# A change to a kernel

A Trainium2 kernel in raw Bass. Each change is traced through the code before it is run; then its result is given, and at the end why.

## The inputs

From the reference program:

~~~python
kernel_name = 'mk_seq_preln_d1_jaxref_r8_a2981b'
_drawn_inputs = setup_inputs
def setup_inputs(seed: int=0):
    np.random.seed(seed)
    _w = jnp.asarray
    def _L0_attn_setup():
        import jax, jax.numpy as jnp
        import numpy as np
        D_K, D_MODEL, NUM_HEADS = (64, 128, 16)
        def _xavier(key, shape):
            fan_in, fan_out = (shape[-2], shape[-1])
            limit = float(np.sqrt(6.0 / (fan_in + fan_out)))
            return jax.random.uniform(key, shape, jnp.float32, -limit, limit)
        key = jax.random.key(seed)
        kx, kq, kk, kv, ko = jax.random.split(key, 5)
        x = jax.random.normal(kx, (2, 256, D_MODEL), dtype=jnp.float32)
        w_q = _xavier(kq, (NUM_HEADS, D_MODEL, D_K))
        w_k = _xavier(kk, (NUM_HEADS, D_MODEL, D_K))
        w_v = _xavier(kv, (NUM_HEADS, D_MODEL, D_K))
        w_o = _xavier(ko, (NUM_HEADS * D_K, D_MODEL))
        return {'x': x, 'w_q': w_q, 'w_k': w_k, 'w_v': w_v, 'w_o': w_o}
    _L0_attn_in = _L0_attn_setup()
    def _L0_ffn_setup():
        import math
        import jax, jax.numpy as jnp
        import numpy as np
        B, S, D, F, E = (8, 256, 128, 512, 8)
        CAPACITY_FACTOR = 1.0
        key = jax.random.key(seed)
        k1, k2, k3, k4 = jax.random.split(key, 4)
        x = jax.random.normal(k1, (B, S, D), dtype=jnp.float32)
        Wr = jax.random.normal(k2, (D, E), dtype=jnp.float32) * (1.0 / math.sqrt(D))
        W1 = jax.random.normal(k3, (E, D, F), dtype=jnp.float32) * (1.0 / math.sqrt(D))
        W2 = jax.random.normal(k4, (E, F, D), dtype=jnp.float32) * (1.0 / math.sqrt(F))
        return {'x': x, 'Wr': Wr, 'W1': W1, 'W2': W2}
    _L0_ffn_in = _L0_ffn_setup()
    _d = {'L0_attn_x': _L0_attn_in['x'], 'L0_attn_w_q': _L0_attn_in['w_q'], 'L0_attn_w_k': _L0_attn_in['w_k'], 'L0_attn_w_v': _L0_attn_in['w_v'], 'L0_attn_w_o': _L0_attn_in['w_o'], 'L0_ffn_Wr': _L0_ffn_in['Wr'], 'L0_ffn_W1': _L0_ffn_in['W1'], 'L0_ffn_W2': _L0_ffn_in['W2']}
    _x0 = _d['L0_attn_x']
    _d['L0_attn_x'] = jax.random.normal(jax.random.fold_in(jax.random.key(seed), 1), (4, 1024, 128), dtype=_x0.dtype)
    del _x0
    return _d
def setup_inputs(seed=0):
    import zlib
    import numpy as np
    out = dict(_drawn_inputs(seed))
    spreads = {}
    factors = {}
    for name, (base, spread) in spreads.items():
        noise = np.random.default_rng([zlib.crc32(name.encode()), seed]).standard_normal(out[name].shape)
        drawn = base * np.exp(spread * noise) if base else spread * noise
        out[name] = jnp.asarray(drawn.astype(out[name].dtype))
    for name, factor in factors.items():
        out[name] = (out[name] * factor).astype(out[name].dtype)
    return out
~~~

## The kernel

This version passes the check below. Parts that the changes do not touch are left out, as marked.

~~~python
from contextlib import ExitStack
import concourse.bass as bass
from concourse import mybir
F32 = mybir.dt.float32
F32R = mybir.dt.float32r
I32 = mybir.dt.int32
U32 = mybir.dt.uint32
BF16 = mybir.dt.bfloat16
ALU = mybir.AluOpType
ACT = mybir.ActivationFunctionType
AX_X = mybir.AxisListType.X
P = 128
# ... lines 13 to 20 stand in the diff
    E, _, F = w_1.shape
    T = B * S
    TT = T // P
    QT = S // P
    KT = S // P
    HT = HALF // P
# ... lines 27 to 31 left out
    ST = CAP // P
    SCALE = 1.0 / float(DK) ** 0.5
    KC = DK + 1
    UNITS = 2 * KT
    assert D == P and 2 * DK == P and 2 * HALF == S and CAP == HALF and PAIRS % 2 == 0 and KT == 8
    x_t = x_in.rearrange("b (n p) d -> b p n d", p=P)
# ... lines 38 to 42 left out
    W = 2 * D + 2
    slots_d = nc.dram_tensor("tokens_by_slot", (E * CAP, W), F32, kind="Internal").ap()
    out_rows = out.rearrange("b s d -> (b s) d")
    with ExitStack() as ctx:
        def sb(name, shape, dt=F32):
            return ctx.enter_context(nc.sbuf_tensor(name, shape, dt))
        def sem(name):
            return ctx.enter_context(nc.semaphore(name))
        x2 = sb("x2", [P, TT * D])
# ... lines 52 to 55 left out
        moments = sb("moments", [P, 2 * B, QT, 2])
        moment_parts = sb("moment_parts", [P, QT, 6])
        roots = sb("roots", [P, 2 * B, 3, QT])
        rows = [sb(f"rows{i}", [P, QT, W]) for i in range(2)]
        blank = sb("blank", [P, W])
        wr = sb("wr", [P, E])
# ... lines 62 to 68 left out
        with ExitStack() as later:
            def sb_later(name, shape, dt=F32):
                return later.enter_context(nc.sbuf_tensor(name, shape, dt))
# ... lines 72 to 78 left out
        keysA = [[sb(f"keysA{i}{p}", [P, S], F32R) for p in range(2)] for i in range(2)]
        queriesA = [[sb(f"queriesA{i}{p}", [P, S], F32R) for p in range(2)] for i in range(2)]
        keysB = [[sb(f"keysB{i}{p}", [KC, S], F32R) for p in range(2)] for i in range(2)]
        queriesB = [[sb(f"queriesB{i}{p}", [KC, S], F32R) for p in range(2)] for i in range(2)]
        hT = sb("hT", [P, T])
        h2T = hT[:, 0:S]
        wst = [sb(f"wst{i}", [P, 6 * DK]) for i in range(2)]
# ... lines 86 to 90 left out
        acc = [sb(f"acc{i}", [P, S]) for i in range(2)]
# ... lines 92 to 94 left out
        mxw = [sb(f"mxw{i}", [P, 2 * HT]) for i in range(2)]
        mxt = [sb(f"mxt{i}", [2 * HT, P], F32R) for i in range(2)]
        ones = sb("ones", [P, DK])
        XE = min(E, KT * S // (ST * W))
        def xe(e):
            at = (e % XE) * ST * W
            return ring[:, at:at + ST * W].rearrange("p (n w) -> p n w", w=W)
        def P_tile(kt, p):
            at = (2 * kt + p) * HALF
# ... lines 104 to 114 stand in the diff
        wr_loaded = sem("wr_loaded")
        consts = sem("consts")
        dve_consts = sem("dve_consts")
        chain = sem("chain")
        moments_ready = sem("moments_ready")
        root_ready = sem("root_ready")
        root_chain = sem("root_chain")
        h_ready = sem("h_ready")
        residual_ready = sem("residual_ready")
        h_turned = sem("h_turned")
# ... lines 125 to 129 left out
        qk_done = sem("qk_done")
        qk_cast = sem("qk_cast")
        key_direct = sem("key_direct")
        qk_low = sem("qk_low")
        high_placed = [sem(f"high_placed{i}") for i in range(2)]
        low_placed = [sem(f"low_placed{i}") for i in range(2)]
        v_done = sem("v_done")
        v_copied = sem("v_copied")
        m_done = [sem(f"m_done{p}") for p in range(2)]
        maxed = sem("maxed")
        c_turned = sem("c_turned")
        c_copied = sem("c_copied")
# ... lines 142 to 153 left out
        blank_ready = sem("blank_ready")
# ... lines 155 to 170 left out
        scattered = [sem(f"scattered{b}") for b in range(B)]
# ... lines 172 to 181 left out
        ye_ready = sem("ye_ready")
        stored = [sem(f"stored{i}") for i in range(2)]
# ... lines 184 to 198 stand in the diff
        LAST = PAIRS - 1
        def in_order(engine, pair):
            for j in range(PAIRS):
# ... lines 202 to 207 stand in the diff
            b, odd = divmod(j - ROUTE_FROM - "abcde".index(role), 2)
            return b if odd == 0 and 0 <= b < B - 1 else None
        def known(j, *which):
# ... lines 211 to 223 stand in the diff
                             wv_d[:, 2 * hp:2 * hp + 2, :]).then_inc(w_loaded[par], 16)
            def load_wo(j, par):
# ... lines 226 to 234 stand in the diff
                s = use % 2
# ... lines 236 to 248 stand in the diff
                             qk_rest[s][0:DK, :].bitcast(F32)).then_inc(low_placed[s], 16)
            def place_max(j, par, h):
                sp.wait_ge(c_copied, 2 * j + h + 1)
                for p in range(2):
                    sp.dma_start(queriesB[par][p][DK:KC, h * HALF:(h + 1) * HALF].bitcast(F32)
                                 .rearrange("o (t q) -> o t q", q=P),
                                 mxt[h][p * HT:(p + 1) * HT, :].bitcast(F32)).then_inc(c_placed, 16)
            def pair(j, par, b):
                nxt = 1 - par
                last = known(j, LAST)
                if not known(j, LAST - 1, LAST):
                    sp.wait_ge(v_done, 2 * j + 2)
                    load_weights(j + 2, par)
                if not last:
                    if not known(j, 0):
                        sp.wait_ge(scores_ready, 2 * UNITS * j)
                    for use in range(4):
                        place(j + 1, nxt, use)
                place_max(j, par, 1)
                if not last:
                    if not known(j, 0):
# ... lines 270 to 278 stand in the diff
                         w_1.rearrange("e d f -> d e f")).then_inc(w1_loaded, 16)
            for c in range(FC):
                sp.dma_start(w2_sb[:, c * E * D:(c + 1) * E * D].rearrange("p (e d) -> p e d", e=E),
                             w_2.rearrange("e (c p) d -> c p e d", p=P)[c]).then_inc(w2_loaded, 16)
            for b in range(B):
                sp.wait_ge(wo_added, 2 * HP * (b + 1))
                sp.dma_start(out_t[b], x2[:, b * S:(b + 1) * S].rearrange("p (n d) -> p n d", d=D)
                             ).then_inc(residual_stored, 16)
            for b in range(B):
                sp.wait_ge(scattered[b], 16 * QT)
            for e in range(E):
                if e >= XE:
                    sp.wait_ge(stored[(e - XE) % 2], 16 * ST * ((e - XE) // 2 + 1))
                sp.dma_start(xe(e), slots_d[e * CAP:(e + 1) * CAP, :].rearrange("(n p) w -> p n w", p=P)
                             ).then_inc(xe_loaded[e % XE], 16)
            for i in range(2):
                sp.wait_ge(stored[i], 16 * ST * E // 2)
        @block.gpsimd
        def _(pool):
            pool.wait_ge(dve_consts, 2)
            pool.affine_select(out=ident[:, :], in_=ident[:, :], compare_op=ALU.is_equal, fill=0.0,
                               base=0, pattern=[[-1, P]], channel_multiplier=1).then_inc(consts, 1)
            pool.affine_select(out=upper[:, :], in_=upper[:, :], compare_op=ALU.is_gt, fill=0.0,
# ... lines 302 to 307 stand in the diff
                ins.then_inc(root_chain, 1)
                pool.wait_ge(root_chain, steps[0])
            def inverse_root(n):
                v, y, t = (roots[:, n, k, :] for k in range(3))
                pool.wait_ge(moments_ready, 2 * n + 2)
                then(pool.tensor_scalar(v, moments[:, n, :, 1], EPS, None, ALU.add))
                then(pool.tensor_scalar(y.bitcast(I32), v.bitcast(I32), -0.5, float(0x5F3759DF), ALU.mult, ALU.add))
                for step in range(3):
                    then(pool.tensor_tensor(t, y, y, ALU.mult))
                    then(pool.tensor_tensor(t, t, v, ALU.mult))
                    then(pool.tensor_scalar(t, t, -0.5, 1.5, ALU.mult, ALU.add))
                    if step < 2:
                        then(pool.tensor_tensor(y, y, t, ALU.mult))
                then(pool.tensor_tensor(y, y, t, ALU.mult))
                then(pool.tensor_tensor(t, moments[:, n, :, 0], y, ALU.mult))
                pool.tensor_scalar(t, t, -1.0, 0.0, ALU.mult, ALU.add).then_inc(root_ready, 1)
            def residual(b):
# ... lines 325 to 334 stand in the diff
                if b >= 2:
                    pool.wait_ge(scattered[b - 2], 16 * QT)
                pool.iota(rows[b % 2][:, :, W - 1].bitcast(I32), pattern=[[P, QT]], base=b * S,
# ... lines 338 to 352 left out
            def split_low_tokens(b, g):
                pool.wait_ge(high_split, 2 * b + g + 1)
                c, at = slice(g * HALF, (g + 1) * HALF), b * S + g * HALF
                pool.tensor_tensor(h_low[:, c], hT[:, at:at + HALF], h_high[:, c].bitcast(F32),
                                   ALU.subtract).then_inc(low_split, 1)
            def add_up(j, h, kt):
# ... lines 359 to 363 left out
                else:
                    pool.wait_ge(summed, 7 * (2 * j + h) + kt - 1)
                    before = acc[h][:, :]
                pool.tensor_tensor(acc[h][:, :], before, P_both(kt), ALU.add).then_inc(summed, 1)
            def pair(j, par, b):
                for h in range(2):
                    for kt in range(1, KT - LAST_BY_PE if known(j, LAST) and h == 1 else KT):
                        if (h, kt) == (0, 4) and not known(j, LAST - 1, LAST):
# ... lines 372 to 379 stand in the diff
                            number_rows(routed(j, "b"))
                        if routed(j, "d") is not None and h == 1 and kt % 2 == 1:
                            scatter(routed(j, "d"), [kt // 2])
                        if routed(j, "e") is not None and h == 0 and kt % 2 == 1:
# ... lines 384 to 389 left out
            pool.wait_ge(residual_stored, 16 * B)
# ... lines 391 to 398 left out
        def _(act):
            def copy_hT(b, g):
                n = 2 * b + g
                act.wait_ge(h_turned, n + 1)
                act.activation(hT[:, n * HALF:(n + 1) * HALF], turn_bank(b, g),
                               ACT.Copy).then_inc(hT_ready, 1)
            for g in range(2):
                copy_hT(0, g)
            def copy_h2T(b, g):
# ... lines 408 to 410 left out
                act.activation(h2T[:, g * HALF:(g + 1) * HALF], turn2_bank(b, g),
                               ACT.Copy).then_inc(h2T_ready, 1)
            def copy_sums(b, g):
                act.wait_ge(h2_ready, 2 * b + 2)
                at = b * S + g * HALF
                act.activation(rows[b % 2][:, g * QT // 2:(g + 1) * QT // 2, D:2 * D],
                               x2[:, at:at + HALF].rearrange("p (t d) -> p t d", d=D), ACT.Copy).then_inc(sum_copied, 1)
            def shares(b):
                act.wait_ge(shifted, b + 1)
                e = ex[:, b * QT:(b + 1) * QT, :]
                act.activation(e, e, ACT.Exp).then_inc(route_exp, 1)
            def normalise(n, b, g, tile, done):
                act.wait_ge(root_ready, n + 1)
                for t in range(g * HT, (g + 1) * HT):
                    i = b * QT + t
                    ins = act.activation(tile(t), x2[:, i * D:(i + 1) * D], ACT.Identity,
# ... lines 427 to 434 stand in the diff
                normalise(B + b, b, g, lambda t: rows[b % 2][:, t, 0:D], h2_ready)
            def clear_slots(n):
                act.wait_ge(blank_ready, 2)
# ... lines 438 to 449 stand in the diff
                act.activation(qk_high[s][:, :], bank, ACT.Copy).then_inc(qk_cast, 1)
            def split_high_weights(j, par):
                act.wait_ge(w_loaded[par], 48 * (j // 2) + 48)
                act.activation(w_high[par][:, :], wst[par][:, 0:4 * DK], ACT.Copy).then_inc(w_high_split, 1)
            def split_high_tokens(b, g):
                act.wait_ge(hT_ready, 2 * b + g + 1)
                if b > 0:
                    act.wait_ge(qk_done, 4 * HP * b - 2 + 2 * g)
                c, at = slice(g * HALF, (g + 1) * HALF), b * S + g * HALF
                act.activation(h_high[:, c], hT[:, at:at + HALF], ACT.Copy).then_inc(high_split, 1)
            def copy_v(j, par, half, bank):
                act.wait_ge(v_done, 2 * j + half + 1)
                act.activation(V[par][:, half * HALF:(half + 1) * HALF], bank,
                               ACT.Copy).then_inc(v_copied, 1)
            def copy_max(j, h, bank):
                act.wait_ge(c_turned, 2 * j + h + 1)
                act.activation(mxt[h][:, :], bank[0:2 * HT, 0:P], ACT.Copy).then_inc(c_copied, 1)
# ... lines 467 to 483 left out
            def pair(j, par, b):
                nxt = 1 - par
                last = known(j, LAST)
                for oct in range(OCTS):
# ... lines 488 to 503 left out
                    if oct in (0, 2) and not last:
                        copy_v(j + 1, nxt, oct // 2, lent_out)
                    if oct == 1:
# ... lines 507 to 514 stand in the diff
                        unit(j, oct, k)
                    if oct == 0 and not known(j, LAST - 1, LAST):
# ... lines 517 to 524 stand in the diff
                        second_norm(routed(j, "b"), oct - 2)
                    if routed(j, "c") is not None and oct < 2:
# ... lines 527 to 539 stand in the diff
                second_norm(B - 1, g)
            for g in range(2):
                copy_h2T(B - 1, g)
# ... lines 543 to 546 left out
            for e in range(E):
                piece = slice(e * F, (e + 1) * F)
                act.activation(w1_high[:, piece], w1_sb[:, piece], ACT.Copy).then_inc(w1_split, 1)
# ... lines 550 to 566 left out
        def _(dve):
# ... lines 568 to 574 left out
            def then(ins):
                steps[0] += 1
                ins.then_inc(chain, 1)
                dve.wait_ge(chain, steps[0])
            def find_moments(n, b, g):
                if n > 0:
                    dve.wait_ge(moments_ready, 2 * n + g)
                for t in range(g * HT, (g + 1) * HT):
                    i = b * QT + t
                    ins = dve.bn_stats(moment_parts[:, t, :], x2[:, i * D:(i + 1) * D])
                then(ins)
                for t in range(g * HT, (g + 1) * HT):
# ... lines 587 to 614 stand in the diff
                t = slice(b * QT, (b + 1) * QT)
                return [a[:, t, :] for a in (lg, ex, hot)] + [cols[:, k, t] for k in range(6)]
# ... lines 617 to 619 left out
            def choose(b, part):
                l, x, h, top, total, first_e, rank, past, slot = of(b)
                if part == 1:
                    then(dve.tensor_reduce(top, l, AX_X, ALU.max))
                    dve.tensor_tensor(x, l, wide(top), ALU.subtract).then_inc(shifted, 1)
# ... lines 625 to 636 left out
            def find_slots(b, part):
# ... lines 638 to 640 left out
                if part == 0:
                    dve.wait_ge(ranks_done, b + 1)
                    then(dve.tensor_tensor(l, made[:, 0:QT, :], base.to_broadcast([P, QT, E]), ALU.add))
                    dve.tensor_tensor(seen[:, b + 1:b + 2, :], made[:, QT:QT + 1, :], base, ALU.add).then_inc(ranks_read, 1)
# ... lines 645 to 649 left out
                then(dve.tensor_tensor(slot, slot, rank, ALU.add))
                dve.tensor_tensor(scatter_at[:, b * QT:(b + 1) * QT], slot, past, ALU.add)
                dve.wait_ge(route_exp, b + 1)
                then(dve.tensor_reduce(total, x, AX_X, ALU.add))
# ... lines 654 to 667 stand in the diff
                    dve.wait_ge(sums_done, HALVES)
                    dve.reciprocal(ps_s[2][:, c], ps_s[2][:, c]).then_inc(recip_done, 1)
# ... lines 670 to 672 left out
            def scale_z(j, h):
# ... lines 674 to 678 left out
                dve.tensor_tensor(zT[h][:, :], by[:, :], zr[h][:, :], ALU.mult).then_inc(z_ready, 1)
            def add_out(j, h, b, bank):
                dve.wait_ge(wo_done, 2 * j + h + 1)
                at = x2[:, b * S + h * HALF:b * S + (h + 1) * HALF]
                dve.tensor_tensor(at, bank, at, ALU.add).then_inc(wo_added, 1)
            def pair(j, par, b):
# ... lines 685 to 687 left out
                for oct in range(OCTS):
                    v = 8 * j + 6 + 2 * oct
                    h, qt = (1, 2) if oct == 0 else (0, 2 * oct - 2) if oct < 3 else (1, 0)
# ... lines 691 to 716 left out
                    if not (last and oct >= 1):
# ... lines 718 to 720 left out
                        reduce_max(v, h, qt, 0)
                    if oct == 1 and not first:
                        recip(j - 1, 1, 2)
                        recip(j - 1, 1, 3)
# ... lines 725 to 730 stand in the diff
                        choose(routed(j, "c"), 1)
# ... lines 732 to 749 stand in the diff
            for quarter in range(4):
                recip(LAST, 1, quarter)
            scale_z(LAST, 1)
            add_out(LAST, 1, B - 1, lent_qk)
# ... lines 754 to 793 left out
        def _(pe):
            pe.wait_ge(consts, 3)
            pe.wait_ge(dve_consts, 6)
            def turn_h(b, g):
                pe.wait_ge(h_ready, 2 * b + g + 1)
                for i in range(HT):
                    mm = pe.transpose(turn_bank(b, g)[:, i * P:(i + 1) * P], h_tok(b)[:, HT * g + i, :], ident[:, :])
                mm.then_inc(h_turned, 1)
            def project_qk(j, par, use, b):
# ... lines 803 to 809 stand in the diff
                    pe.wait_ge(w_low_split, j - 1)
                    pe.wait_ge(low_split, 2 * b + half + 1)
                    pe.matmul(bank, w_low[par][:, w], h_high[:, c], start=True, stop=False)
                    pe.matmul(bank, w_high[par][:, w], h_low[:, c], start=False, stop=False)
                    mm = pe.matmul(bank, w_high[par][:, w], h_high[:, c], start=False, stop=True)
                mm.then_inc(qk_done, 1)
            def project_v(j, par, half, b, bank):
                pe.wait_ge(w_loaded[par], 48 * (j // 2) + 48)
                for i in range(HT):
                    t = b * S + half * HALF + i * P
# ... lines 820 to 845 stand in the diff
            def scores(j, par, oct, k):
# ... lines 847 to 852 stand in the diff
                    if k == 0:
                        pe.wait_ge(exp_done, 2 * UNITS * j + 8 * oct)
# ... lines 855 to 861 left out
            def values(j, par, oct):
# ... lines 863 to 867 left out
                for i in range(4):
                    kt = 4 * (oct % 2) + i
                    pe.wait_ge(exp_done, 2 * UNITS * j + 8 * oct + 2 * i + 2)
                    for p in range(2):
                        mm = pe.matmul(ps_z[p * DK:(p + 1) * DK, :],
# ... lines 873 to 890 left out
            def turn_h2(b, g):
                pe.wait_ge(h2_ready, 2 * b + g + 1)
                for i in range(HT):
                    mm = pe.transpose(turn2_bank(b, g)[:, i * P:(i + 1) * P], rows[b % 2][:, HT * g + i, 0:D], ident[:, :])
                mm.then_inc(h2_turned, 1)
            def make_logits(b):
                pe.wait_ge(wr_loaded, 16)
                pe.wait_ge(h2T_ready, 2 * b + 2)
                for t in range(QT):
                    mm = pe.matmul(lent_turn[:, t * E:(t + 1) * E], h2T[:, t * P:(t + 1) * P], wr[:, :],
                                   start=True, stop=True)
                mm.then_inc(logits_done, 1)
            def count_ranks(b):
# ... lines 904 to 907 left out
                for t in range(QT):
                    one = hot_b[:, b, t * E:(t + 1) * E].rearrange("p (o e) -> p o e", o=1)
                    mm = pe.matmul(made[:, t + 1:QT + 1, :], ones_b[:, :], one.to_broadcast([P, QT - t, E]),
                                   start=False, stop=(t == QT - 1), skip_group_check=True)
                mm.then_inc(ranks_done, 1)
            def pair(j, par, b):
                nxt = 1 - par
                first, last = known(j, 0), known(j, LAST)
# ... lines 916 to 922 stand in the diff
                            pe.wait_ge(sums_copied, 2 * j + (oct - 1) // 2)
                        scores(j, par, oct, k)
                    if not last and oct < 2:
                        pe.wait_ge(maxed, all_out - 1)
                        project_qk(j + 1, nxt, 2 + oct, next_b)
                    if oct >= 2 and not known(j, LAST - 1, LAST):
                        pe.wait_ge(maxed, all_out - 1)
# ... lines 930 to 932 left out
                    if not (last and oct >= 2):
                        pe.wait_ge(maxed, all_out)
# ... lines 935 to 948 left out
                    if not last and oct == 3:
                        turn_max(j + 1, 0, lent_max)
                    for k in range(5, 8):
                        scores(j, par, oct, k)
                    v = 8 * j + 6 + 2 * oct
# ... lines 954 to 962 stand in the diff
                            pe.wait_ge(wo_added, 2 * j + oct // 2 - 1)
                        if turn is not None:
                            pe.wait_ge(hT_ready, 2 * turn[0] + turn[1] + 1)
                        if c is not None and oct < 2:
# ... lines 967 to 971 left out
                        if oct in (1, 3):
                            pe.wait_ge(c_copied, 2 * j + 2 + oct // 2)
# ... lines 974 to 990 left out
                        softmax_sums(j, 0)
                    if visits:
# ... lines 993 to 1020 stand in the diff
            project_out(LAST, 1, 1, lent_qk)
            pe.wait_ge(wo_added, 2 * PAIRS)
            for g in range(2):
                turn_h2(B - 1, g)
# ... lines 1025 to 1028 left out
            def turn_tokens(e):
# ... lines 1030 to 1032 left out
                for i in range(ST):
                    mm = pe.transpose(ps_t[e % 2][:, i * P:(i + 1) * P], xe(e)[:, i, 0:D], ident[:, :])
# ... lines 1035 to 1082 left out
~~~

## The check

Each version is built for the chip and then run in the instruction-level simulator with its race detector on. The run must end, and the outputs must be finite and agree with the reference within bounds. A version can fail by a data race, a semaphore race, a deadlock, NaN or inf, wrong values, a read of memory that it has not written, or a refusal by the build. The simulator fills memory that was never written with NaN and refuses most reads of bytes that still belong to an earlier tile.

## Change 1, to the kernel above

~~~diff
--- before.py
+++ after.py
@@ -13,8 +13,6 @@
 HALF = 512
 EPS = 1e-5
 OCTS = 4
-EARLY_NORM_AT = [{0: (2, 0), 1: (2, 1), 3: (3, 0)}, {0: (3, 1)}]
-EARLY_TURN_AT = [{0: (1, 0), 1: (1, 1), 2: (2, 0), 3: (2, 1)}, {1: (3, 0), 2: (3, 1)}]
 def block_kernel(nc, x_in, w_q, w_k, w_v, w_o, w_r, w_1, w_2, out):
     B, S, D = x_in.shape
     H, _, DK = w_q.shape
@@ -104,11 +102,18 @@
             return ring[:, at:at + HALF]
         def P_both(kt):
             return ring[:, kt * S:(kt + 1) * S]
-        ps_s = [ctx.enter_context(nc.psum_tensor(f"ps_s{i}", [P, HALF], F32)) for i in range(3)]
+        ps_w = ctx.enter_context(nc.psum_tensor("ps_w", [P, 2 * S], F32))
         ps_m = [ctx.enter_context(nc.psum_tensor(f"ps_m{i}", [P, S], F32)) for i in range(2)]
-        ps_z = ctx.enter_context(nc.psum_tensor("ps_z", [P, HALF], F32))
+        ps_s = [ps_w[:, i * HALF:(i + 1) * HALF] for i in range(3)]
+        ps_z = ps_w[:, 3 * HALF:4 * HALF]
+        ps_v = [[m[:, :] for m in ps_m], [ps_w[:, 0:S], ps_w[:, S:2 * S]]]
         lent_qk, lent_turn = ps_m[1][:, 0:HALF], ps_m[1][:, HALF:S]
         lent_out, lent_max = ps_m[0][:, 0:HALF], ps_m[0][:, HALF:S]
+        x_first = sem("x_first")
+        keys_filled = sem("keys_filled")
+        first_cast = sem("first_cast")
+        first_low = sem("first_low")
+        first_placed = [sem(f"first_placed{g}") for g in range(2)]
         x_loaded = [sem(f"x_loaded{b}") for b in range(B)]
         w_loaded = [sem(f"w_loaded{i}") for i in range(2)]
         wo_loaded = [sem(f"wo_loaded{i}") for i in range(2)]
@@ -184,15 +189,14 @@
         def h_tok(b):
             return rows[0][:, :, (b % 2) * D:(b % 2 + 1) * D]
         def turn_bank(b, g):
-            return ps_s[g][:, :] if b == 0 else lent_turn
+            return ps_s[g] if b == 0 else lent_turn
         def turn2_bank(b, g):
             return lent_qk if (g == 1 and b == B - 1) else lent_turn
         def qk_bank(j, use):
-            if j == 0:
-                return ps_m[1 - use // 2][:, (use % 2) * HALF:(use % 2 + 1) * HALF]
-            if j == 1 and use < 2:
-                return ps_s[use][:, :]
-            return lent_qk
+            return ps_s[1] if (j, use) == (1, 0) else lent_qk
+        first_k = [ps_m[0][:, g * HALF:(g + 1) * HALF] for g in range(2)]
+        first_q = [ps_m[1][:, 0:HALF], ps_s[0]]
+        first_rest_k, first_rest_q = (a[:, :].bitcast(F32R) for a in acc)
         block = ctx.enter_context(nc.Block())
         LAST_BY_PE = 2
         CLEAR_FROM, CLEARED = 3, 2 * P
@@ -202,6 +206,8 @@
                 pair(j, j % 2, j // HP)
         SPLIT_IN = {0: 0}
         SPLIT_IN.update((HP * b - 2, b) for b in range(1, B))
+        def early(j, ahead):
+            return j + ahead if 1 <= j + ahead < B else None
         ROUTE_FROM = PAIRS - 9
         assert all(ROUTE_FROM + 2 * b >= HP * (b + 1) + 1 for b in range(1, B - 1)) and ROUTE_FROM + 2 * B <= PAIRS
         def routed(j, role):
@@ -211,13 +217,17 @@
             return j in which
         @block.sync
         def _(sp):
-            for b in range(B):
+            for g in range(2):
+                sp.dma_start(x2[:, g * HALF:(g + 1) * HALF].rearrange("p (n d) -> p n d", d=D),
+                             x_t[0][:, g * HT:(g + 1) * HT, :]).then_inc(x_loaded[0] if g else x_first, 16)
+            def load_tokens(b):
                 sp.dma_start(x2[:, b * S:(b + 1) * S].rearrange("p (n d) -> p n d", d=D),
                              x_t[b]).then_inc(x_loaded[b], 16)
-            sp.dma_start(wr[:, :], w_r).then_inc(wr_loaded, 16)
             def load_weights(j, par):
                 hp = j % HP
                 view = wst[par][:, 0:4 * DK].rearrange("p (h t k) -> p h t k", h=2, t=2)
+                if j == 0:
+                    view = wst[par][:, 0:4 * DK].rearrange("p (t h k) -> p h t k", h=2, t=2)
                 sp.dma_start(view[:, :, 0, :], wq_d[:, 2 * hp:2 * hp + 2, :]).then_inc(w_loaded[par], 16)
                 sp.dma_start(view[:, :, 1, :], wk_d[:, 2 * hp:2 * hp + 2, :]).then_inc(w_loaded[par], 16)
                 sp.dma_start(wst[par][:, 4 * DK:6 * DK].rearrange("p (h k) -> p h k", h=2),
@@ -226,9 +236,33 @@
                 sp.dma_start(wo[par][:, :].rearrange("p (o d) -> p o d", o=1),
                              wo_d[:, j % HP:j % HP + 1, :]).then_inc(wo_loaded[par], 16)
             load_weights(0, 0)
+            load_tokens(1)
+            load_weights(1, 1)
             load_wo(0, 0)
-            load_weights(1, 1)
+            load_tokens(2)
             load_wo(1, 1)
+            def place_first():
+                own = [slice(0, DK), slice(DK, P)]
+                sp.wait_ge(first_cast, 4)
+                for p in range(2):
+                    sp.dma_start(keysB[0][p][0:DK, :].bitcast(F32),
+                                 keysA[0][p][own[p], :].bitcast(F32)).then_inc(first_placed[0], 16)
+                for g in range(2):
+                    c = slice(g * HALF, (g + 1) * HALF)
+                    sp.wait_ge(first_cast, 6 + 2 * g)
+                    for p in range(2):
+                        sp.dma_start(queriesA[0][p][own[1 - p], c].bitcast(F32),
+                                     queriesA[0][p][own[p], c].bitcast(F32)).then_inc(first_placed[g], 16)
+                    if g == 0:
+                        sp.wait_ge(first_low, 4)
+                        for p in range(2):
+                            sp.dma_start(keysA[0][p][own[1 - p], :].bitcast(F32),
+                                         first_rest_k[own[p], :].bitcast(F32)).then_inc(first_placed[0], 16)
+                    sp.wait_ge(first_low, 6 + 2 * g)
+                    sp.dma_start(queriesB[0][1][0:DK, c].bitcast(F32),
+                                 first_rest_q[own[1], c].bitcast(F32)).then_inc(first_placed[g], 16)
+                    if g == 0:
+                        place_max(0, 0, 0)
             def place(j, par, use):
                 half, p = divmod(use, 2)
                 c = slice(half * HALF, (half + 1) * HALF)
@@ -236,13 +270,13 @@
                 upper_rows, lower_rows = slice(0, DK), slice(DK, P)
                 hi, lo = (upper_rows, lower_rows) if p == 0 else (lower_rows, upper_rows)
                 q, k = qk_high[s][0:DK, :].bitcast(F32), qk_high[s][DK:P, :].bitcast(F32)
-                sp.wait_ge(qk_cast, 4 * j + use + 1)
+                sp.wait_ge(qk_cast, 4 * (j - 1) + use + 1)
                 if use < 3:
                     sp.dma_start(keysA[par][p][hi, c].bitcast(F32), k).then_inc(high_placed[s], 16)
                 sp.dma_start(queriesA[par][p][hi, c].bitcast(F32), q).then_inc(high_placed[s], 16)
                 sp.dma_start(queriesA[par][p][lo, c].bitcast(F32), q).then_inc(high_placed[s], 16)
                 sp.dma_start(keysB[par][p][0:DK, c].bitcast(F32), k).then_inc(high_placed[s], 16)
-                sp.wait_ge(qk_low, 4 * j + use + 1)
+                sp.wait_ge(qk_low, 4 * (j - 1) + use + 1)
                 sp.dma_start(keysA[par][p][lo, c].bitcast(F32),
                              qk_rest[s][DK:P, :].bitcast(F32)).then_inc(low_placed[s], 16)
                 sp.dma_start(queriesB[par][p][0:DK, c].bitcast(F32),
@@ -270,9 +304,9 @@
                         sp.wait_ge(wo_done, 2 * j)
                         load_wo(j + 1, nxt)
                     place_max(j + 1, nxt, 0)
-            for use in range(4):
-                place(0, 0, use)
-            place_max(0, 0, 0)
+            place_first()
+            load_tokens(3)
+            sp.dma_start(wr[:, :], w_r).then_inc(wr_loaded, 16)
             in_order(sp, pair)
             sp.wait_ge(scores_ready, UNITS * HALVES)
             sp.dma_start(w1_sb[:, :].rearrange("p (e f) -> p e f", e=E),
@@ -302,6 +336,12 @@
                                base=0, pattern=[[1, P]], channel_multiplier=-1).then_inc(consts, 1)
             pool.iota(iota_e, pattern=[[0, QT], [1, E]], base=0, channel_multiplier=0,
                       allow_small_or_imprecise_dtypes=True).then_inc(consts, 1)
+            pool.wait_ge(consts, 3)
+            for n in range(4):
+                if n > 0:
+                    pool.wait_ge(keys_filled, n)
+                pool.memset(keysB[n // 2][n % 2][DK:KC, :].bitcast(F32), -1.0).then_inc(keys_filled, 1)
+            pool.wait_ge(keys_filled, 4)
             steps = [0]
             def then(ins):
                 steps[0] += 1
@@ -325,10 +365,7 @@
                 pool.wait_ge(h_ready, 2 * b + 2)
                 at = x2[:, b * S:(b + 1) * S].rearrange("p (t d) -> p t d", d=D)
                 pool.tensor_tensor(at, at, h_tok(b), ALU.add).then_inc(residual_ready, 1)
-            for b in range(B):
-                inverse_root(b)
-                if b < 2:
-                    residual(b)
+            residual(0)
             def number_rows(b):
                 if b == 0:
                     pool.wait_ge(slots_cleared, 16 * (E * CAP // CLEARED))
@@ -372,8 +409,10 @@
                             split_low_weights(j + 2, par)
                         if j in SPLIT_IN and kt == 5:
                             split_low_tokens(SPLIT_IN[j], h)
-                        if known(j, 0, 1) and (h, kt) == (1, 3):
-                            residual(2 + j)
+                        if early(j, 1) is not None and (h, kt) == (1, 1):
+                            inverse_root(early(j, 1))
+                        if early(j, 0) is not None and (h, kt) == (0, 5):
+                            residual(early(j, 0))
                         if routed(j, "a") is not None and (h, kt) == (1, 5):
                             inverse_root(B + routed(j, "a"))
                         if routed(j, "b") is not None and (h, kt) == (0, 3):
@@ -427,8 +466,9 @@
                                          bias=roots[:, n, 2, t:t + 1], scale=roots[:, n, 1, t:t + 1])
                 ins.then_inc(done, 1)
             def first_norm(b, g):
-                act.wait_ge(residual_ready, b - 1)
-                act.wait_ge(h_turned, 2 * (b - 1))
+                if b >= 2:
+                    act.wait_ge(residual_ready, b - 1)
+                    act.wait_ge(h_turned, 2 * (b - 1))
                 normalise(b, b, g, lambda t: h_tok(b)[:, t, :], h_ready)
             def second_norm(b, g):
                 act.wait_ge(row_numbers, b + 1)
@@ -438,12 +478,16 @@
                 act.dma_start(slots_d[n * CLEARED:(n + 1) * CLEARED, :].rearrange("(p n) w -> p n w", p=P),
                               blank[:, :].rearrange("p (o w) -> p o w", o=1).to_broadcast([P, CLEARED // P, W])
                               ).then_inc(slots_cleared, 16)
+            def cast_first(done, bank, to, c):
+                act.wait_ge(qk_done, done)
+                for p, r in enumerate((slice(0, DK), slice(DK, P))):
+                    act.activation(to[0][p][r, c], bank[r, :], ACT.Copy).then_inc(first_cast, 1)
             def cast_qk(j, par, use):
                 s = use % 2
                 bank = qk_bank(j, use)
-                if not (known(j, 0) and use < 2):
-                    act.wait_ge(high_placed[s], (112 if s else 128) * j + 64 * (use // 2))
-                    act.wait_ge(qk_low, 4 * j + use - 1)
+                if not (known(j, 1) and use < 2):
+                    act.wait_ge(high_placed[s], (112 if s else 128) * (j - 1) + 64 * (use // 2))
+                    act.wait_ge(qk_low, 4 * (j - 1) + use - 1)
                 act.wait_ge(qk_done, 4 * j + use + 1)
                 if use == 3:
                     act.activation(keysA[par][1][DK:P, HALF:S], bank[DK:P, :], ACT.Copy).then_inc(key_direct, 1)
@@ -507,8 +551,8 @@
                         copy_max(j, 1, lent_max)
                     if oct == 3 and not last:
                         copy_max(j + 1, 0, lent_max)
-                    if known(j, 0, 1) and oct in EARLY_TURN_AT[j]:
-                        copy_hT(*EARLY_TURN_AT[j][oct])
+                    if early(j, 0) is not None and oct in (1, 2):
+                        copy_hT(early(j, 0), oct - 1)
                     if routed(j, "c") is not None and oct < 2:
                         copy_h2T(routed(j, "c"), oct)
                     for k in range(5, 8):
@@ -517,8 +561,10 @@
                         split_high_weights(j + 2, par)
                     if j in SPLIT_IN and oct in (0, 2):
                         split_high_tokens(SPLIT_IN[j], oct // 2)
-                    if known(j, 0, 1) and oct in EARLY_NORM_AT[j]:
-                        first_norm(*EARLY_NORM_AT[j][oct])
+                    if early(j, 1) is not None and oct == 3:
+                        first_norm(early(j, 1), 0)
+                    if early(j, 0) is not None and oct == 0:
+                        first_norm(early(j, 0), 1)
                     if CLEAR_FROM <= j < CLEAR_FROM + E * CAP // CLEARED // OCTS:
                         clear_slots(OCTS * (j - CLEAR_FROM) + oct)
                     if routed(j, "b") is not None and oct >= 2:
@@ -527,13 +573,16 @@
                         copy_sums(routed(j, "c"), oct)
                     if routed(j, "c") is not None and oct == 3:
                         shares(routed(j, "c"))
-            for use in range(4):
-                cast_qk(0, 0, use)
-            copy_v(0, 0, 0, ps_s[2][:, :])
-            copy_v(0, 0, 1, ps_z[:, :])
-            for use in range(2):
-                cast_qk(1, 1, use)
-            copy_max(0, 0, ps_s[2])
+            first_half, second_half = slice(0, HALF), slice(HALF, S)
+            cast_first(1, first_k[0], keysA, first_half)
+            cast_first(2, first_k[1], keysA, second_half)
+            cast_first(3, first_q[0], queriesA, first_half)
+            cast_first(4, first_q[1], queriesA, second_half)
+            cast_qk(1, 1, 0)
+            copy_v(0, 0, 0, ps_s[2])
+            copy_v(0, 0, 1, ps_z)
+            copy_max(0, 0, lent_max)
+            cast_qk(1, 1, 1)
             in_order(act, pair)
             copy_z(LAST, 1)
             for g in range(2):
@@ -587,28 +636,30 @@
                     ins = dve.bn_aggr(moments[:, n, t, :], moment_parts[:, t, :])
                 ins.then_inc(moments_ready, 1)
             def first_moments(b, g):
-                dve.wait_ge(x_loaded[b], 16)
+                dve.wait_ge(x_first if (b, g) == (0, 0) else x_loaded[b], 16)
                 find_moments(b, b, g)
-            def first_norm(b, g):
-                dve.wait_ge(root_ready, b + 1)
-                dve.wait_ge(moments_ready, 2 * b + 2)
+            def inverse_root():
+                v, y, t = (roots[:, 0, k, :] for k in range(3))
+                dve.wait_ge(moments_ready, 2)
+                then(dve.tensor_scalar(v, moments[:, 0, :, 1], EPS, None, ALU.add))
+                then(dve.tensor_scalar(y.bitcast(I32), v.bitcast(I32), -0.5, float(0x5F3759DF), ALU.mult, ALU.add))
+                for _ in range(3):
+                    then(dve.scalar_tensor_tensor(out=t, in0=y, scalar=-0.5, in1=y, op0=ALU.mult, op1=ALU.mult))
+                    then(dve.tensor_tensor(t, t, v, ALU.mult))
+                    then(dve.scalar_tensor_tensor(out=y, in0=t, scalar=1.5, in1=y, op0=ALU.add, op1=ALU.mult))
+            def first_norm(g):
                 for t in range(g * HT, (g + 1) * HT):
-                    i = b * QT + t
-                    ins = dve.tensor_scalar(h_tok(b)[:, t, :], x2[:, i * D:(i + 1) * D], moments[:, b, t, 0:1],
-                                            roots[:, b, 1, t:t + 1], ALU.subtract, ALU.mult)
+                    ins = dve.tensor_scalar(h_tok(0)[:, t, :], x2[:, t * D:(t + 1) * D], moments[:, 0, t, 0:1],
+                                            roots[:, 0, 1, t:t + 1], ALU.subtract, ALU.mult)
                 ins.then_inc(h_ready, 1)
-            for b in range(3):
-                for g in range(2):
-                    first_moments(b, g)
             for g in range(2):
-                first_norm(0, g)
+                first_moments(0, g)
+            inverse_root()
             for g in range(2):
-                first_moments(3, g)
-            for i in range(2):
-                for p in range(2):
-                    dve.memset(keysB[i][p][DK:KC, :].bitcast(F32), -1.0).then_inc(dve_consts, 1)
-            for g in range(2):
-                first_norm(1, g)
+                first_norm(g)
+            dve.memset(blank[:, :], 0.0).then_inc(blank_ready, 1)
+            dve.wait_ge(blank_ready, 1)
+            dve.memset(blank[:, W - 1:W].bitcast(I32), T).then_inc(blank_ready, 1)
             def wide(a):
                 return a.rearrange("p (t o) -> p t o", o=1).to_broadcast([P, QT, E])
             def of(b):
@@ -654,14 +705,19 @@
                 dve.reciprocal(rows[b % 2][:, :, 2 * D], total).then_inc(index_ready, 1)
             def low_qk(j, use):
                 s = use % 2
-                if not (j == 0 and use < 2):
-                    dve.wait_ge(low_placed[s], 32 * (2 * j + use // 2))
-                dve.wait_ge(qk_cast, 4 * j + use + 1)
+                if not (j == 1 and use < 2):
+                    dve.wait_ge(low_placed[s], 32 * (2 * (j - 1) + use // 2))
+                dve.wait_ge(qk_cast, 4 * (j - 1) + use + 1)
                 dve.tensor_tensor(qk_rest[s][:, :], qk_bank(j, use), qk_high[s][:, :].bitcast(F32),
                                   ALU.subtract).then_inc(qk_low, 1)
-            def reduce_max(v, h, qt, p):
+            def low_first(cast, bank, high, rest, c):
+                for p, r in enumerate((slice(0, DK), slice(DK, P))):
+                    dve.wait_ge(first_cast, cast + p + 1)
+                    dve.tensor_tensor(rest[p][r, c], bank[r, :], high[0][p][r, c].bitcast(F32),
+                                      ALU.subtract).then_inc(first_low, 1)
+            def reduce_max(v, h, qt, p, banks=0):
                 dve.wait_ge(m_done[p], v + 1)
-                dve.tensor_reduce(mxw[h][:, p * HT + qt:p * HT + qt + 1], ps_m[p][:, :], AX_X, ALU.max).then_inc(maxed, 1)
+                dve.tensor_reduce(mxw[h][:, p * HT + qt:p * HT + qt + 1], ps_v[banks][p], AX_X, ALU.max).then_inc(maxed, 1)
             def recip(j, h, quarter):
                 c = slice(quarter * P, (quarter + 1) * P)
                 if known(j, LAST) and h == 1:
@@ -725,6 +781,8 @@
                     if oct == 3:
                         recip(j, 0, 2)
                         recip(j, 0, 3)
+                    if early(j, 1) is not None and oct < 2:
+                        first_moments(early(j, 1), oct)
                     if routed(j, "a") is not None and oct in (0, 2):
                         second_moments(routed(j, "a"), oct // 2)
                     if routed(j, "c") is not None and oct == 2:
@@ -732,18 +790,18 @@
                         choose(routed(j, "c"), 2)
                     if routed(j, "d") is not None and oct == 0:
                         find_slots(routed(j, "d"), 1)
-            for use in range(4):
-                low_qk(0, use)
+            first_half, second_half = slice(0, HALF), slice(HALF, S)
+            low_first(0, first_k[0], keysA, [first_rest_k] * 2, first_half)
+            low_first(2, first_k[1], keysA, [first_rest_k] * 2, second_half)
+            low_first(4, first_q[0], queriesA, [queriesB[0][0], first_rest_q], first_half)
             for v in range(4):
                 for p in (1, 0):
-                    reduce_max(v, v // 4, v % 4, p)
+                    reduce_max(v, 0, v, p, 1 - v % 2)
+            low_first(6, first_q[1], queriesA, [queriesB[0][0], first_rest_q], second_half)
             for use in range(2):
                 low_qk(1, use)
             for p in (1, 0):
                 reduce_max(4, 1, 0, p)
-            dve.memset(blank[:, :], 0.0).then_inc(blank_ready, 1)
-            dve.wait_ge(blank_ready, 1)
-            dve.memset(blank[:, W - 1:W].bitcast(I32), T).then_inc(blank_ready, 1)
             in_order(dve, pair)
             scale_z(LAST, 0)
             add_out(LAST, 0, B - 1, lent_out)
@@ -803,7 +861,7 @@
                 half, p = divmod(use, 2)
                 w, c = slice(p * P, (p + 1) * P), slice(half * HALF, (half + 1) * HALF)
                 bank = qk_bank(j, use)
-                if known(j, 0, 1):
+                if known(j, 1):
                     pe.wait_ge(w_loaded[par], 48)
                     mm = pe.matmul(bank, wst[par][:, w], hT[:, c], start=True, stop=True)
                 else:
@@ -820,26 +878,37 @@
                     mm = pe.matmul(bank[:, i * P:(i + 1) * P], hT[:, t:t + P],
                                    wst[par][:, 4 * DK:6 * DK], start=True, stop=True)
                 mm.then_inc(v_done, 1)
-            def max_scores(v, par, h, qt):
+            def project_first(w, c, bank):
+                pe.wait_ge(w_loaded[0], 48)
+                pe.matmul(bank, wst[0][:, w], hT[:, c], start=True, stop=True).then_inc(qk_done, 1)
+            def max_scores(v, par, h, qt, banks=0):
                 at = h * HALF + qt * P
-                if not (v == 0):
+                if v >= 4:
                     pe.wait_ge(maxed, 2 * v)
+                elif v >= 2:
+                    pe.wait_ge(maxed, 2 * (v - 1))
                 for kh in range(2):
                     for p in (1, 0):
                         r = slice(p * DK, (p + 1) * DK)
-                        mm = pe.matmul(ps_m[p][:, kh * HALF:(kh + 1) * HALF], queriesA[par][p][r, at:at + P],
+                        mm = pe.matmul(ps_v[banks][p][:, kh * HALF:(kh + 1) * HALF], queriesA[par][p][r, at:at + P],
                                        keysA[par][p][r, kh * HALF:(kh + 1) * HALF], start=True, stop=True)
                         if kh == 1:
                             mm.then_inc(m_done[p], 1)
             def highs_placed(j):
-                pe.wait_ge(high_placed[0], 128 * j + 128)
-                pe.wait_ge(high_placed[1], 112 * j + 64)
-                pe.wait_ge(key_direct, j + 1)
+                pe.wait_ge(high_placed[0], 128 * j)
+                pe.wait_ge(high_placed[1], 112 * j - 48)
+                pe.wait_ge(key_direct, j)
             def later_highs_placed(j):
-                pe.wait_ge(high_placed[1], 112 * j + 112)
+                pe.wait_ge(high_placed[1], 112 * j)
             def operands_placed(j):
-                for s in range(2):
-                    pe.wait_ge(low_placed[s], 64 * j + 64)
+                if j == 0:
+                    pe.wait_ge(first_placed[0], 16 * 7)
+                    pe.wait_ge(first_low, 8)
+                    pe.wait_ge(qk_low, 2)
+                    pe.wait_ge(keys_filled, 4)
+                else:
+                    for s in range(2):
+                        pe.wait_ge(low_placed[s], 64 * j)
             def turn_max(j, h, bank):
                 pe.wait_ge(maxed, 8 * (2 * j + h) + 8)
                 pe.transpose(bank[0:2 * HT, 0:P], mxw[h][:, :], ident[:, :]).then_inc(c_turned, 1)
@@ -847,6 +916,8 @@
                 h, kt, p = oct // 2, 4 * (oct % 2) + k // 2, k % 2
                 if k == 0 and oct == 0:
                     operands_placed(j)
+                if k == 0 and oct == 2 and j == 0:
+                    pe.wait_ge(first_placed[1], 16 * 3)
                 if k == 0 and oct % 2 == 0:
                     pe.wait_ge(c_placed, 32 * (2 * j + h) + 32)
                 if not (known(j, 0) and oct == 0 and k < 3):
@@ -916,7 +987,7 @@
                 next_b, second_b = (j + 1) // HP, (j + 2) // HP
                 for oct in range(OCTS):
                     all_out = 16 * j + 12 + 4 * oct
-                    turn = EARLY_TURN_AT[j].get(oct) if known(j, 0, 1) else None
+                    turn = (early(j, 0), oct - 1) if early(j, 0) is not None and oct in (1, 2) else None
                     c = routed(j, "c")
                     for k in range(3):
                         if k == 2 and (oct == 3 or oct == 1 and not first):
@@ -954,9 +1025,9 @@
                     visits = not (last and oct >= 1)
                     if visits:
                         if not last and oct < 2:
-                            pe.wait_ge(qk_low, 4 * (j + 1) + 3 + oct)
+                            pe.wait_ge(qk_low, 4 * j + 3 + oct)
                         if oct >= 2 and not known(j, LAST - 1, LAST):
-                            pe.wait_ge(qk_low, 4 * (j + 2) + oct - 1)
+                            pe.wait_ge(qk_low, 4 * (j + 1) + oct - 1)
                         if not last and oct in (0, 2):
                             pe.wait_ge(v_copied, 2 * (j + 1) + oct // 2 + 1)
                         if not first and oct in (1, 3):
@@ -993,28 +1064,32 @@
                         visit(v + 1, 1)
             for g in range(2):
                 turn_h(0, g)
+            first_half, second_half = slice(0, HALF), slice(HALF, S)
             pe.wait_ge(hT_ready, 1)
-            project_qk(0, 0, 0, 0)
+            project_first(slice(P, 2 * P), first_half, first_k[0])
             pe.wait_ge(hT_ready, 2)
-            for use in range(1, 4):
-                project_qk(0, 0, use, 0)
-            project_v(0, 0, 0, 0, ps_s[2][:, :])
-            project_v(0, 0, 1, 0, ps_z[:, :])
-            for use in range(2):
-                project_qk(1, 1, use, 0)
-            highs_placed(0)
-            pe.wait_ge(qk_low, 4)
-            for v in range(4):
-                max_scores(v, 0, v // 4, v % 4)
-            pe.wait_ge(v_copied, 1)
-            turn_max(0, 0, ps_s[2])
-            later_highs_placed(0)
-            for v in range(4, 6):
-                max_scores(v, 0, v // 4, v % 4)
+            project_first(slice(P, 2 * P), second_half, first_k[1])
+            project_first(slice(0, P), first_half, first_q[0])
+            pe.wait_ge(first_cast, 6)
+            max_scores(0, 0, 0, 0, 1)
+            pe.wait_ge(first_low, 6)
+            max_scores(1, 0, 0, 1)
+            for v in range(2, 4):
+                max_scores(v, 0, 0, v, 1 - v % 2)
+            pe.wait_ge(maxed, 6)
+            project_first(slice(0, P), second_half, first_q[1])
+            project_qk(1, 1, 0, 0)
+            project_v(0, 0, 0, 0, ps_s[2])
+            project_v(0, 0, 1, 0, ps_z)
+            turn_max(0, 0, lent_max)
+            project_qk(1, 1, 1, 0)
+            pe.wait_ge(first_cast, 8)
+            pe.wait_ge(qk_low, 2)
+            pe.wait_ge(c_copied, 1)
+            max_scores(4, 0, 1, 0)
+            max_scores(5, 0, 1, 1)
             pe.wait_ge(v_copied, 2)
-            pe.wait_ge(qk_low, 6)
-            pe.wait_ge(c_copied, 1)
-            pe.wait_ge(dve_consts, 10)
+            pe.wait_ge(first_low, 8)
             in_order(pe, pair)
             project_out(LAST, 1, 0, lent_out)
             softmax_sums(LAST, 1, LAST_BY_PE)
~~~

### Trace

1. Hunks in order.
- Constants: both EARLY tables go.
- PSUM: one `ps_w` [P, 2048] replaces `ps_s` and `ps_z`; `ps_v` gives two bank sets; new semaphores `x_first`, `keys_filled`, `first_cast`, `first_low`, `first_placed`.
- Banks: `qk_bank` loses j = 0; `first_k`, `first_q`, and `acc` as `first_rest_*`.
- `early(j, ahead)` is new.
- sp: split token load, (t h k) weight view for j = 0, `place_first`, counts shifted by one pair, late `load_tokens(3)` and `wr`.
- pool: `keysB` row fills; the loop `inverse_root(b)` over B goes; `inverse_root(early(j, 1))` and `residual(early(j, 0))` enter `pair`.
- act: `first_norm` guards, `cast_first`, `early` turns and norms, new prologue.
- dve: own `inverse_root()` for n = 0, `first_norm(g)`, `low_first`, `first_moments` inside `pair`, earlier `blank`.
- pe: `project_first`, `max_scores` on alternating banks, shifted waits, new prologue.

2. PSUM space and legality. `ps_w` holds 2048 fp32 = 8 KiB, four banks; the two `ps_m` hold two banks each. Eight banks in all, and each slice of 512 columns starts on a bank boundary. Each projection or score matmul still writes one bank.

3. Weight view at j = 0. With (t h k), columns 0:128 are q of both heads and 128:256 are k. `project_first(slice(P, 2 * P), ...)` therefore gives k with head 0 on rows 0:64 and head 1 on rows 64:128. That agrees with `own[p]` and with `hi` in `place`. The reload of `wst[0]` waits `v_done` 2, and both `project_v` calls come after all `project_first` matmuls; the Trainium skill's tensor engine notes have matmuls start and complete in program order, so the reload is ordered.

4. Does v = 0 on `ps_w` overwrite live turns? `turn_bank(0, g)` is `ps_s[0]` and `ps_s[1]`; PE has waited `hT_ready` 2 before `max_scores(0, 0, 0, 0, 1)`, so ACT has read both. v = 1 writes `ps_m` after `first_low` 6 and `first_cast` 6, the last uses of k and of q's first half. v = 2 needs `maxed` 2 (both reductions of v = 0), v = 3 needs `maxed` 4 (v = 1). `project_first` into `ps_s[0]` follows `maxed` 6, so v = 2 has been reduced. `turn_max` needs `maxed` 8 before it touches `lent_max`. v = 4 waits `c_copied` 1, `qk_low` 2 and `first_cast` 8. This region is ordered.

5. Counts of the first placement. `first_placed[0]` receives two `keysB`, two `queriesA`, two `keysA` and one `queriesB` copies: 7 × 16 = 112, matching `16 * 7`. `first_placed[1]` receives 3 × 16 = 48, matching. `first_cast` goes to 8 and `first_low` to 8, by twos. `place_max(0, 0, 0)` waits `c_copied` 1, which depends on `maxed` 8 and not on the second query half, so no cycle closes there.

6. `acc` as staging. acc[0] is read by `keysA` copies counted in the 112 awaited before the first scores of pair 0; acc[1] by the copy counted in the 48 awaited at oct 2. The softmax sums that overwrite each one consume exponentials of those scores. The exact wait in `add_up` is among left-out lines; the verdict does not need it.

7. Shifted qk counts. `cast_qk(1, 1, 0)` waits `qk_done` 5: four from `project_first` and one from `project_qk(1, 1, 0)`. `low_qk(1, 0)` waits `qk_cast` 1. For j = 2, use 0, `high_placed[0]` is asked for 128 × 1, and pair 1 supplies 64 at each of uses 0 and 2. Consistent.

8. Constants. PE's old wait for `dve_consts` 10 covered six other increments plus four fills; the fills now increment `keys_filled`, and `operands_placed(0)` waits `keys_filled` 4. The remaining `dve_consts` 6 matches what the old total left. The rows at DK:KC do not overlap the copies into 0:DK.

9. Norm of image 0. DVE waits `x_first` and then `x_loaded[0]`, then `moments_ready` 2, and runs its own Newton steps: t = -0.5·y², t·v, y·(t + 1.5), each through `then`, thrice. `first_norm(g)` gives `h_ready` 2. This `inverse_root` ends with an increment of `chain` only; it never touches `root_ready`.

10. Who counts `root_ready` now? Pool's `inverse_root(n)` ends with `.then_inc(root_ready, 1)`. Before, n = 0, 1, 2, 3 ran in order, so after n the value was n + 1. Now Pool's first call is `inverse_root(early(0, 1))`, n = 1, in pair 0 at (h, kt) = (1, 1). Its own wait, `moments_ready` 4, is met by DVE's `first_moments(1, 0)` and `(1, 1)` at octs 0 and 1. After it `root_ready` is 1, not 2.

11. Who waits on it? ACT in pair 0, oct 3: `first_norm(early(j, 1), 0)` is `first_norm(1, 0)`; the new guard skips the two waits for b = 1, and `normalise(1, 1, 0, ...)` runs `act.wait_ge(root_ready, n + 1)`, that is 2. This line stands just above the diff's hunk for `first_norm` and is unaltered. No printed increment besides Pool's exists.

12. Can Pool bring the second increment while ACT is held? Its next call is `inverse_root(2)` in pair 1 at (1, 1). In pair 1, Pool first meets (0, 5), where `residual(early(1, 0))` is `residual(1)` and waits `h_ready` 2·1 + 2 = 4. `h_ready` stands at 2 from DVE. The other two come from ACT's `first_norm(1, 0)` and `first_norm(1, 1)`, the first of which is the instruction held in step 11. Thus ACT waits for Pool's second root and Pool waits for ACT's norm.

13. Is some other path around it? Pair 1's exponentials also lie behind ACT's held wait on the same in-order queue, so PE and DVE run dry as well. With `root_ready` permanently at 1, every schedule stops at the end of pair 0.

14. Remaining places. Pool's `residual(0)` waits `h_ready` 2, after both DVE norms have read x2. `load_tokens(3)` follows `place_first`, whose waits were traced in step 5. The later `inverse_root(B + b)` would give the same count short by one, but they are never reached.

15. Weighing: the prologue's bank swaps and placements trace as ordered, and no build refusal or unwritten read appears in the printed lines. The root count is short by one because image 0's root moved to DVE without a `root_ready` increment, while `normalise` still asks for n + 1. It is certain on every schedule, so the forecast is a deadlock between ACT in pair 0, oct 3 and Pool in pair 1.

Verdict before the run: it deadlocks (chance of passing: 3 in 100).

### Result

The version deadlocked.

~~~text
DeadlockException: Deadlock detected!
simulate(): machine quiescent with 21 timeline(s) still parked — deadlock:
  core 0 I-10783: parked on SemWait { wait: SyncWait { sync_type: semaphore, id: 146, ant_name: Some("exp_done"), wait_mode: sem_ge_imm, wait_value: Some(33), wait_reg: None }, receive_overhead_ns: 29 }
  core 0 I-148: parked on SemWait { wait: SyncWait { sync_type: semaphore, id: 130, ant_name: Some("qk_cast"), wait_mode: sem_ge_imm, wait_value: Some(7), wait_reg: None }, receive_overhead_ns: 0 }
  core 0 I-1570: parked on SemWait { wait: SyncWait { sync_type: semaphore, id: 146, ant_name: Some("exp_done"), wait_mode: sem_ge_imm, wait_value: Some(36), wait_reg: None }, receive_overhead_ns: 8 }
  core 0 I-3579: parked on SemWait { wait: SyncWait { sync_type: semaphore, id: 119, ant_name: Some("root_ready"), wait_mode: sem_ge_imm, wait_value: Some(2), wait_reg: None }, receive_overhead_ns: 8 }
[cut]
~~~

## Trying a fix

Steps 10 and 11 found this: the printed wait for `root_ready` 2 is ACT's `normalise(1, 1, 0, ...)`, while Pool alone counts and stands at 1. `exp_done` 33 and 36 are pair 1's starved consumers. The list is cut. `normalise` must ask for n.

~~~diff
--- before.py
+++ after.py
@@ -460,5 +460,5 @@
                 act.activation(e, e, ACT.Exp).then_inc(route_exp, 1)
             def normalise(n, b, g, tile, done):
-                act.wait_ge(root_ready, n + 1)
+                act.wait_ge(root_ready, n)
                 for t in range(g * HT, (g + 1) * HT):
                     i = b * QT + t
~~~

Pool computes roots 1, 2, 3 and then B onward in order, so root n brings `root_ready` to exactly n. The same line serves `second_norm`, whose count was also one short. All increments come from Pool in order, so no early pass opens. Image 0's norm stays on DVE. The remaining risk is a fault hidden beyond pair 0, in the moved residuals, turns or shifted qk counts; those trace as ordered. Chance of passing: 85 in 100.

The patched version passed the check.

The run confirms the cause and the count: ACT passes `normalise` with n, and the outputs agree with the reference; the patched version was not run on a chip. The patch cures the fault, adds no order, and leaves image 0's root on DVE, so nothing of the change is given up. That `exp_done` 33 and 36 belong to "pair 1's starved consumers" rests partly on left-out waits, so it is likely, not shown.

## Why change 1 failed

The rule comes from the code: a threshold must count the increments still made. Before the change, `for b in range(B): inverse_root(b)` on Pool incremented `root_ready` for n = 0 to 3 in order, so n + 1 was right.

A chip would hang too: the wait can never be met, and the Trainium skill's page on hangs lists unsatisfiable semaphore waits as a cause. Not run on a chip.

The trace in hindsight. The forecast before the run was right. Steps 10 and 11 decided it.

Step 6 is false in "acc[1] by the copy counted in the 48": acc[1] is `first_rest_q`, read by two copies, of which the one for g = 0 counts in the 112.

Step 12's "Pool first meets (0, 5)" passes over `add_up` at kt = 1, which reads `P_both(1)`; its wait is left out, but the parked `exp_done` 36 likely is it. `residual(1)` would be a later block. Step 13 already gives the deeper reason.

Step 5 is false in "and not on the second query half": PE issues `project_first` for that half before `turn_max(0, 0, lent_max)`, and ACT runs its `cast_first` before `copy_max(0, 0, lent_max)`. No cycle closes there all the same, because none of that printed work waits on a copy of `place_first`.

The patched version bears out the order of the prologue in the simulator only.

To carry over. When a change drops any increment of a counting semaphore, for instance by moving one piece of work to another engine, recount every threshold on that semaphore, including waits in helpers that the diff leaves unchanged.
